# A change to a kernel

A Trainium2 kernel in raw Bass. Each change is traced through the code before it is run; then its result is given, and at the end why.

## The kernel

This version passes the check below. Parts that the changes do not touch are left out, as marked.

~~~python
import itertools
from contextlib import ExitStack
import concourse.bass as bass
from concourse import mybir
F32 = mybir.dt.float32
F32R = mybir.dt.float32r
BF16 = mybir.dt.bfloat16
I32 = mybir.dt.int32
U32 = mybir.dt.uint32
ALU = mybir.AluOpType
ACT = mybir.ActivationFunctionType
AX = mybir.AxisListType
P = 128
LN_EPS = 1e-5
H, E = 16, 8
G, J = 4, 4
NP = 3
PIECES_OF_ROWS = ((0, 0), (1, 0), (2, 0), (0, 1), (1, 1), (2, 1), (0, 2), (1, 2))
U = H // 2
SCALE = 1.0 / float(E) ** 0.5
CEILING = 30.0
CH = 16
END = ("y2", "lg", "ct")
PROJ = ("q2", "k2", "v2")
NORMS = ("nq", "nk")
SELF = ("qk1", "v1", "s1", "p1T", "y1", "x1T")
TURN = ("T0", "T1", "aT")
HALVES = ("k2", "qk1", "s1", "v2", "p1T", "y1")
SLOTS = {0: (("k2", "X"), ("q2", "Y")), 1: (("k2", "X"), ("qk1", "Y"), ("T0", "X"), ("T1", "Y")), 2: (("qk1", "Y"), ("aT", "X"), ("worst", "Y")),
         3: (("nk", "X"),), 4: (("nq", "X"), ("s1", "Y")), 5: (("v2", "X"), ("s1", "Y")), 6: (("v2", "X"),), 7: (("v1", "Y"),), 8: (("p1T", "X"),), 9: (("p1T", "X"),),
         10: (("y2", "Y"),), 11: (("y1", "X"),), 12: (("y1", "X"),), 14: (("ct", "X"),), 15: (("x1T", "Y"),)}
ORDER = tuple(dict.fromkeys(s for n in range(CH) for s in SLOTS.get(n, ())))
OPENING = (("qk1", -2, "Y"), ("k2", -1, "X"), ("s1", -2, "Y"), ("v2", -1, "X"), ("qk1", -1, "Z"), ("p1T", -2, "X"), ("v1", -2, "Y"),
           ("y1", -2, "X"), ("s1", -1, "Y"), ("x1T", -2, "X"), ("q2", -1, "X"), ("p1T", -1, "X"), ("v1", -1, "Y"), ("y1", -1, "X"),
           ("x1T", -1, "Y"))
DVE_OPENING = (("k2", -1), ("s1", -2), ("v2", -1), ("p1T", -2), ("v1", -2), ("y1", -2), ("y1_statistics", -2), ("s1", -1), ("x1", -2),
               ("x1T", -2), ("q2", -1), ("p1T", -1), ("v1", -1), ("y1", -1), ("y1_statistics", -1), ("x1", -1), ("x1T", -1))
EXP_BEFORE = {"qk1": 3, "s1": 6}
DVE_ORDER = ("outputs1", "early", "T0", "T1", "aT", "worst", "q2", "k2", "nk", "nq", "s1", "v2", "attended", "v1", "p1T", "outputs0", "y2", "y2_statistics", "lg", "y1",
             "y1_statistics", "x2", "x1", "x1T", "ct")
def parts(i, B):
    return ((END if 1 <= i <= B else ()) + (PROJ if 0 <= i + 1 < B else ()) + (NORMS if 0 <= i < B else ()) + (SELF if 0 <= i + 2 < B else ())
            + (("early",) if i == B - 1 else ()) + (TURN if i == B else ()) + (("worst",) if i == B else ())
            + (("attended",) if 1 <= i < B else ()) + (("outputs0",) if 0 <= i < B else ()) + (("outputs1",) if 1 <= i <= B else ())
            + (("x1", "y1_statistics") if 0 <= i + 2 < B else ()) + (("x2", "y2_statistics") if 1 <= i <= B else ()))
def fill_numbers(B):
    at, bank_of, count = {}, {}, {"X": 0, "Y": 0, "Z": 0}
    rounds = [(step, i, bank) for i in range(B + 1) for step, bank in ORDER if step in parts(i, B)]
    for step, i, bank in OPENING + tuple(rounds):
        count[bank] += 1
        at[step, i], bank_of[step, i] = count[bank], bank
    return at, bank_of
def wait_apart(eng, w, sem, count):
    if isinstance(count, int):
        eng.wait_ge(sem, count)
        return
    eng.compute_val(count)
    eng.wait_ge(w["sem"], w["n"])
    eng.wait_ge(sem, count)
def routing_buffers(sb, QT, NE):
    r = {n: sb(n, [P, QT, NE]) for n in ("rank", "position", "mine")}
    r["chosen"] = sb("chosen", [P, QT, NE], BF16)
    r.update({n: sb(n, [P, QT]) for n in ("top", "first", "slot_f")})
    r["slot"] = sb("slot", [P, QT], U32)
    return r
def choose(V, link, r, route, logits):
    QT, NE = r["rank"].shape[1:]
    link(V.tensor_reduce(r["top"][:], logits, AX.X, ALU.max))
    for n in range(QT):
        last = V.scalar_tensor_tensor(r["rank"][:, n], logits[:, n], r["top"][:, n:n + 1], route["rank"], ALU.is_equal, ALU.mult)
    link(last)
    link(V.tensor_reduce(r["first"][:], r["rank"][:], AX.X, ALU.max))
    return V.tensor_tensor(r["chosen"][:], r["rank"][:], r["first"][:].unsqueeze(2).broadcast_to([P, QT, NE]), ALU.is_equal)
def count_chosen(mm, bank, r, w):
    NE = r["rank"].shape[2]
    first, second = r["chosen"][:, 0], r["chosen"][:, 1]
    earlier, ones = w["counting"][:, 0], w["counting"][:, 1]
    mm(bank[:, 0:NE], earlier, first)
    mm(bank[:, NE:2 * NE], earlier, second, True, False)
    mm(bank[:, NE:2 * NE], ones, first, False, True)
    mm(bank[:, 2 * NE:3 * NE], ones, first, True, False)
    return mm(bank[:, 2 * NE:3 * NE], ones, second, False, True)
def place_chosen(V, link, r, w, counts):
    QT, NE = r["rank"].shape[1:]
    link(V.tensor_tensor(r["position"][:], counts[:, 0:QT * NE].rearrange("p (t e) -> p t e", t=QT),
                         w["next_slot"][:].unsqueeze(1).broadcast_to([P, QT, NE]), ALU.add))
    link(V.tensor_tensor(w["next_slot"][:], w["next_slot"][:], counts[:, QT * NE:(QT + 1) * NE], ALU.add))
    link(V.tensor_tensor(r["mine"][:], r["position"][:], r["chosen"][:], ALU.mult))
    link(V.tensor_reduce(r["slot_f"][:], r["mine"][:], AX.X, ALU.add))
    return V.tensor_copy(r["slot"][:], r["slot_f"][:])
EARLY = 5
def list_buffers(sb, NE, NT):
    NS = NT + NE - 1
    r = {n: sb(n, [P, NE]) for n in ("tokens", "tiles")}
    r["over"] = sb("over", [P, NE, NT])
    r["used"] = sb("used", [P, NE])
    for name, n in (("early", EARLY), ("late", NS - EARLY)):
        t = {k: sb(name + "_" + k, [P, NE]) for k in ("tiles", "start", "ends", "before", "jump")}
        t.update({k: sb(name + "_" + k, [P, n, NE]) for k in ("past", "jumps")})
# ... lines 100 to 106 left out
def tiles_over(V, link, r, c, tokens, tiles):
    NE, NT = r["over"].shape[1:]
    link(V.tensor_tensor(r["over"][:], tokens.unsqueeze(2).broadcast_to([P, NE, NT]),
                         c["steps"].unsqueeze(1).broadcast_to([P, NE, NT]), ALU.is_gt))
    return V.tensor_reduce(tiles, r["over"][:], AX.X, ALU.add)
def lay_out(V, link, c, t, ready, NT):
# ... lines 113 to 120 left out
    link(V.tensor_tensor(t["before"][:], t["tiles"][:], t["ends"][:], ALU.subtract))
# ... lines 122 to 127 left out
def list_early(V, link, w):
    r, c, t = w["list"], w["route_consts"], w["list"]["early"]
    NT = r["over"].shape[2]
    link(V.scalar_tensor_tensor(r["tokens"][:], w["next_slot"][:], float(1 - P), c["region"], ALU.add, ALU.subtract))
    V.tensor_copy(t["start"][:], c["region_tile"])
    link(tiles_over(V, link, r, c, r["tokens"][:], t["tiles"][:]))
    lay_out(V, link, c, t, w["early_ready"], NT)
    link(V.tensor_scalar(r["used"][:], t["ends"][:], float(EARLY), None, ALU.min))
    link(V.scalar_tensor_tensor(r["used"][:], t["before"][:], float(-EARLY), r["used"][:], ALU.max, ALU.add))
def list_late(V, link, w):
    r, c, t = w["list"], w["route_consts"], w["list"]["late"]
    NT = r["over"].shape[2]
    link(V.tensor_tensor(r["tokens"][:], w["next_slot"][:], c["region"], ALU.subtract))
    link(V.tensor_tensor(t["start"][:], c["region_tile"], r["used"][:], ALU.add))
    link(tiles_over(V, link, r, c, r["tokens"][:], r["tiles"][:]))
    link(V.tensor_tensor(t["tiles"][:], r["tiles"][:], r["used"][:], ALU.subtract))
    lay_out(V, link, c, t, w["list_ready"], NT)
def load_tile(sp, w, s, tile, landed):
    rows = w["slots"].rearrange("(s p) c -> p s c", p=P)
    sp.dma_start(w["experts_buffers"]["xs"][:, s, :], rows[:, bass.ds(tile, 1)].rearrange("p s c -> p (s c)")).then_inc(landed, 16)
def fill_up(eng, w, experts_, tiles, filled_up):
    NE, NT = w["list"]["over"].shape[1:]
    for e in experts_:
        start = e * (NT + 1) * P
        row = eng.value_load(w["list"]["next_slot"][0:1, e:e + 1], min_val=start, max_val=start + (NT + 1 - tiles) * P)
        eng.dma_start(w["slots"][bass.ds(row, tiles * P)].rearrange("(n p) c -> p n c", p=P),
                      w["empty"][:].unsqueeze(1).broadcast_to([P, tiles, w["empty"].shape[1]])).then_inc(filled_up, 16)
ROUTE_LINKS = 7
def attention(nc, ctx, w, io):
    B, S, D = io["x"].shape
    SC = io["ctxT"].shape[1] // B
    QT, KT = S // P, SC // P
    x_t = io["x"].rearrange("b (t p) d -> b p t d", p=P)
    at, bank_of = fill_numbers(B)
    def x1T_of(b):
        return w["x1T"][:, bass.ds(b, 1)].rearrange("p b s -> p (b s)")
    def sb(name, shape, dt=F32):
        return ctx.enter_context(nc.sbuf_tensor(name, shape, dt))
    def sem(name):
        return w["whole"].enter_context(nc.semaphore(name))
# ... lines 168 to 170 left out
    qkT1 = sb("qkT1", [P, 2, S])
    v1 = sb("v1", [P, QT, D])
    negmax1 = sb("negmax1", [P, QT])
    shift1 = sb("shift1", [P, QT])
    p1 = sb("p1", [P, QT, S])
    sum1 = sb("sum1", [P, QT])
    rsum1 = sb("rsum1", [P, QT])
    p1T = sb("p1T", [P, QT, S])
    bv_cols = sb("bv_cols", [P, P])
    wvo = sb("wvo", [P, 2, D])
# ... lines 181 to 184 left out
    rstd1 = sb("rstd1", [P, QT])
    x1 = sb("x1", [P, QT, D])
    ctxb = sb("ctxb", [P, SC])
    qsplit = sb("qsplit", [P, NP, S], BF16)
# ... lines 189 to 202 left out
    att_rows = sb("att_rows", [P, QT, E, H])
    aT = sb("aT", [P, S])
    t2 = sb("t2", [P, QT, D])
    st2 = sb("st2", [P, QT, 6])
# ... lines 207 to 212 left out
    NE = w["next_slot"].shape[1]
# ... lines 214 to 218 left out
    qd = nc.dram_tensor("q_parts", [NP, P, S], BF16).ap()
    step_of_numbers = sb("step_of_numbers", [P, QT, 4], I32)
    od = nc.dram_tensor("outputs_and_sums", [P, G, S], F32).ap()
    psS = ctx.enter_context(nc.psum_tensor("psS", [P, 2, J * S], F32))
    psO = ctx.enter_context(nc.psum_tensor("psO", [P, G, S], F32))
    psX = ctx.enter_context(nc.psum_tensor("psX", [P, 512], F32))
    psY = ctx.enter_context(nc.psum_tensor("psY", [P, 512], F32))
# ... lines 226 to 228 left out
    def filled_by(step, i):
        return filled[bank_of[step, i]], at[step, i]
    def taken_from(step, i):
        return taken[bank_of[step, i]], at[step, i]
# ... lines 233 to 253 left out
    worst = sb("worst", [P, 1])
# ... lines 255 to 258 left out
    ROWS = len(PIECES_OF_ROWS)
    QD_IN, QST_IN, KST_IN = 16, 6 * 16, ROWS * 16
    scores_done, probs_ready, pv_done, o_taken = (sem(n) for n in ("scores_done", "probs_ready", "pv_done", "o_taken"))
    block = w["block"]
    def load_q(eng, i, q, halves):
        eng.wait_ge(qd_in, QD_IN * (i + 2))
        for first in range(0, ROWS, NP):
            n = min(NP, ROWS - first)
            for half in halves:
                eng.dma_start(qst[16 * first + half:16 * (first + n):2, q, half].rearrange("p u s -> p (u s)"),
                              qd[0:n].rearrange("n (e h u) s -> h (n e) (u s)", h=2, u=U)[half]).then_inc(qst_in, 16)
    def rounds(eng, one):
        for i in range(B + 1):
            one(i, i % 2, parts(i, B))
    @block.sync
    def _(sp):
# ... lines 275 to 279 left out
        def load_next_x(i):
            if i + 4 < B:
                sp.wait_ge(*filled_by("v1", i))
                load_x(i + 4)
        def store_q(i):
            sp.wait_ge(qlow_ready, i + 2)
            sp.dma_start(qd.rearrange("n p s -> p n s"), qsplit[:]).then_inc(qd_in, 16)
        def move_k(i, q):
            sp.wait_ge(klow_ready, i + 2)
            for n, (_, piece) in enumerate(PIECES_OF_ROWS):
                sp.dma_start(kst[16 * n:16 * n + 16, q], ksplit[:, piece]).then_inc(kst_in, 16)
        def load_background():
            for dst, src in itertools.islice(background, 2):
                sp.dma_start(dst, src).then_inc(w["background_in"], 16)
# ... lines 294 to 301 left out
        sp.dma_start(*w["late_load"]).then_inc(w["late_in"], 16)
        sp.wait_ge(*filled_by("v2", -1))
        load_ctx(1)
        load_next_x(-2)
# ... lines 306 to 310 left out
        load_next_x(-1)
        def one(i, p, steps):
            if 0 < i + 3 < B:
                sp.wait_ge(xb_ready, i + 3)
# ... lines 315 to 330 left out
            if "k2" in steps:
# ... lines 332 to 337 left out
                load_q(sp, i, q, (0, 1))
                sp.wait_ge(*filled_by("v2", i))
                if i + 2 < B:
                    load_ctx(i + 2)
# ... lines 342 to 354 left out
    def _(pe):
        def mm_whole(out_, l, r, start=True, stop=True, **k):
            return nc.tensor.matmul(out_, l, r, start=start, stop=stop, **k)
        def mm_columns(out_, l, r, start=True, stop=True):
            for n in range(P // 32):
                last = mm_whole(out_[32 * n:32 * n + 32], l[:, 32 * n:32 * n + 32], r, start, stop,
                          tile_position=(0, 32 * n), skip_group_check=True)
            return last
        def turn_columns(out_, l, ident):
            return mm_columns(out_, l, ident)
        def step(name, i, p, half=None):
# ... lines 366 to 384 left out
            elif name == "s1":
# ... lines 386 to 389 left out
                if first:
                    pe.wait_ge(*taken_from("qk1", i))
                for n in halves:
                    last = mm(bank[:, n * S:(n + 1) * S], qkT1[:, 0, n * P:(n + 1) * P], qkT1[:, 1, :])
            elif name == "p1T":
                if first:
                    pe.wait_ge(*taken_from("s1", i))
                for kt in halves:
                    for n in range(QT):
                        last = turn(bank[:, kt * S + n * P:kt * S + (n + 1) * P],
                                                   p1[:, n, kt * P:(kt + 1) * P], w["ident"])
            elif name == "y1":
                if first:
                    pe.wait_ge(*taken_from("v1", i))
                for n in halves:
                    for kt in range(QT):
# ... lines 406 to 410 left out
            elif name == "q2":
                pe.wait_ge(*taken_from("x1T", i - 1))
                last = mm(bank[:, 0:S], w["wq2"][:], x1T_of(i + 1))
            elif name == "k2":
# ... lines 415 to 445 left out
            elif name == "aT":
                pe.wait_ge(*taken_from("T1", i))
                for n in range(QT):
                    last = nc.tensor.transpose(bank[:, n * P:(n + 1) * P], att_rows[:, n].rearrange("p e h -> p (e h)"), w["ident"])
# ... lines 450 to 467 left out
        def times_v(i, p, c):
            g, kt = c // KT, c % KT
            if c % 8 == 0 and (i > 0):
                pe.wait_ge(o_taken, 2 * i - 1 + c // 8)
            pe.wait_ge(probs_ready, CH * i + c + 1)
            for j in range(J):
                last = mm_whole(psO[32 * j:32 * j + 32, g, :], vaug[:, p, kt, G * g + j, :], p2[:, c % NP2, j * S:(j + 1) * S],
                          start=kt == 0, stop=kt == KT - 1, tile_position=(0, 32 * j), skip_group_check=True)
            last.then_inc(pv_done, 1)
        def one(i, p, steps):
            cross = 0 <= i < B
            for c in range(CH):
                if cross and c + 1 < CH:
                    scores(i, p, c + 1)
                if cross and c == CH - 1 and "k2" in steps:
                    scores(i + 1, 1 - p, 0)
                for name, _ in SLOTS.get(c, ()):
                    if name in steps:
                        step(name, i, p, int(any(name == earlier for n in range(c) for earlier, _ in SLOTS.get(n, ()))) if name in HALVES else None)
                if cross:
                    times_v(i, p, c)
# ... lines 489 to 501 left out
    def _(act):
        def projected(i):
            bank = ps[bank_of["qk1", i]]
            act.wait_ge(*filled_by("qk1", i))
            nc.scalar.activation(qkT1[:, 0, :], bank[:, 0:S], ACT.Identity, bias=w["bcol"][:, 0:1])
            nc.scalar.activation(qkT1[:, 1, :], bank[:, S:2 * S], ACT.Identity,
                                 bias=w["bcol"][:, 1:2]).then_inc(taken[bank_of["qk1", i]], 1)
        def exponentials(i):
            act.wait_ge(shift_ready, i + 3)
            for n in range(QT):
                last = nc.scalar.activation(p1[:, n, :], ps[bank_of["s1", i]][:, n * S:(n + 1) * S], ACT.Exp, scale=SCALE,
                                            bias=shift1[:, n:n + 1], accum_out=sum1[:, n:n + 1])
            last.then_inc(taken[bank_of["s1", i]], 1)
        def one(i, p, steps):
            cross = 0 <= i < B
            for c in range(CH):
# ... lines 518 to 545 left out
    def _(dve):
        V = nc.vector
        def read(name, i):
            dve.wait_ge(*filled_by(name, i))
            return ps[bank_of[name, i]]
        def took(name, i, ins):
            ins.then_inc(taken[bank_of[name, i]], 1)
        def split(name, i, dst, rest, n, bias, high_ready):
            bank = read(name, i)
            V.tensor_scalar(dst[:, 0, :], bank[:, 0:n], bias, None, ALU.add).then_inc(high_ready, 1)
            dve.wait_ge(high_ready, i + 2)
            took(name, i, V.scalar_tensor_tensor(rest[:], bank[:, 0:n], bias, dst[:, 0, :], ALU.add, ALU.subtract))
        def statistics(src, src_ready, st, st_ready, mv, mv_ready, ve, ve_ready, count):
            dve.wait_ge(src_ready, count)
            for n in range(QT):
                last = V.bn_stats(st[:, n, :], src[:, n, :])
            last.then_inc(st_ready, 1)
            wait_apart(dve, w, st_ready, count)
            for n in range(QT):
                last = V.bn_aggr(mv[:, n, :], st[:, n, :])
            last.then_inc(mv_ready, 1)
            dve.wait_ge(mv_ready, count)
            V.tensor_scalar(ve[:], mv[:, :, 1], LN_EPS, None, ALU.add).then_inc(ve_ready, 1)
        def outputs(half, count):
            dve.wait_ge(pv_done, count)
            V.tensor_copy(oS[:, 2 * half:2 * half + 2], psO[:, 2 * half:2 * half + 2]).then_inc(o_taken, 1)
        def step(name, i, p):
# ... lines 573 to 592 left out
            elif name == "y2":
# ... lines 594 to 599 left out
                dve.sem_inc(taken[bank_of[name, i]], 1)
            elif name == "y2_statistics":
                statistics(t2, t2_ready, st2, st2_ready, mv2, mv2_ready, ve2, ve2_ready, i)
            elif name == "s1":
                bank = read(name, i)
                V.tensor_reduce(negmax1[:], bank[:].rearrange("p (t k) -> p t k", t=QT), AX.X, ALU.max,
                                negate=True).then_inc(negmax_ready, 1)
                dve.wait_ge(negmax_ready, i + 3)
                V.tensor_scalar(shift1[:], negmax1[:], SCALE, None, ALU.mult).then_inc(shift_ready, 1)
            elif name == "nq":
                took(name, i, V.tensor_reduce(w["qnorm"][:, bass.ds(i, 1)], read(name, i)[:, 0:S], AX.X, ALU.max))
            elif name == "nk":
                took(name, i, V.tensor_reduce(w["knorm"][:, bass.ds(i, 1)], read(name, i)[:], AX.X, ALU.max))
            elif name == "p1T":
                bank = read(name, i)
                V.reciprocal(rsum1[:], sum1[:]).then_inc(rsum_ready, 1)
                took(name, i, V.tensor_copy(p1T[:].rearrange("p t d -> p (t d)"), bank[:]))
            elif name == "y1":
                bank = read(name, i)
                dve.wait_ge(xb_ready, i + 3)
# ... lines 620 to 625 left out
                dve.sem_inc(taken[bank_of[name, i]], 1)
            elif name == "y1_statistics":
                statistics(t1, t1_ready, st1, st1_ready, mv1, mv1_ready, ve1, ve1_ready, i + 3)
            elif name in ("T0", "T1"):
                n = int(name == "T1")
                T = read(name, i)[:].rearrange("p (h c) -> p h c", c=32)
                V.reciprocal(rden_rows[:, n, :], T[:, :, E]).then_inc(rden_rows_ready, 1)
                dve.wait_ge(rden_rows_ready, n + 1)
                took(name, i, V.tensor_tensor(att_rows[:, n].rearrange("p e h -> p h e"), T[:, :, 0:E],
                                           rden_rows[:, n, :].unsqueeze(2).broadcast_to([P, H, E]), ALU.mult))
            elif name == "aT":
                V.tensor_copy(aT[:], read(name, i)[:, 0:S]).then_inc(aT_ready, 1)
                dve.wait_ge(aT_ready, i)
                dve.sem_inc(taken[bank_of[name, i]], 1)
            elif name == "worst":
                bank = read(name, i)
                V.tensor_reduce(worst_all[:], bank[0:1, 0:P], AX.X, ALU.max).then_inc(worst_all_ready, 1)
                dve.wait_ge(worst_all_ready, 1)
                dve.sem_inc(taken[bank_of[name, i]], 1)
                V.tensor_scalar(w["unbounded"][:], worst_all[:], 0.98 * (CEILING / SCALE) ** 2, 0.0,
                                ALU.is_le, ALU.is_equal).then_inc(w["decided"], 1)
            elif name in ("lg", "ct"):
                links = [0 if name == "lg" else 4]
                def link(ins):
                    links[0] += 1
                    ins.then_inc(routed, 1)
                    dve.wait_ge(routed, (ROUTE_LINKS + 1) * (i - 1) + links[0])
                if name == "lg":
                    dve.wait_ge(mv2_ready, i)
                    for n in range(QT):
# ... lines 656 to 658 left out
                else:
# ... lines 660 to 666 left out
                    assert links[0] == ROUTE_LINKS + 1
            elif name == "attended":
                dve.wait_ge(att_in, 32 * i)
                V.reciprocal(rden[:], oT[:, 1]).then_inc(rden_ready, 1)
                dve.wait_ge(rden_ready, i)
                V.tensor_tensor(aT[:], oT[:, 0], rden[:], ALU.mult).then_inc(aT_ready, 1)
            elif name == "x1":
                dve.wait_ge(rstd1_ready, i + 3)
                if i > -2:
                    dve.wait_ge(x1b_ready, i + 2)
                for n in range(QT):
                    last = V.tensor_scalar(x1[:, n, :], t1[:, n, :], mv1[:, n, 0:1], rstd1[:, n:n + 1], ALU.subtract, ALU.mult)
                last.then_inc(x1_ready, 1)
            elif name == "x2":
                dve.wait_ge(rstd2_ready, i)
                if i >= 2:
# ... lines 683 to 685 left out
                last.then_inc(x2_ready, 1)
            elif name == "early":
                list_early(V, list_link, w)
            elif name == "outputs0":
                if i >= 1:
                    dve.wait_ge(o_out, 16 * i)
                outputs(0, CH * i + 8)
            elif name == "outputs1":
                outputs(1, CH * i)
                if i == B:
                    V.tensor_tensor(prod[:], w["qnorm"][:], w["knorm"][:], ALU.mult).then_inc(norms_ready, 1)
                    dve.wait_ge(norms_ready, 1)
                    V.tensor_reduce(worst[:], prod[:], AX.X, ALU.max).then_inc(worst_ready, 1)
            elif name == "x1T":
                took(name, i, V.tensor_copy(x1T_of(i + 2), read(name, i)[:, 0:S]))
        def x1b_of(b):
            return w["x1b"][:, bass.ds(b, 1)].rearrange("p b t d -> p (b t) d")
        links_of_list = [0]
        def list_link(ins):
            links_of_list[0] += 1
            ins.then_inc(listed, 1)
            dve.wait_ge(listed, links_of_list[0])
        def one(i, p, steps):
            for name in DVE_ORDER:
                if name in steps:
                    step(name, i, p)
        dve.wait_ge(w["sem"], w["n"])
# ... lines 713 to 728 left out
    def _(pool):
        Q = nc.gpsimd
        def rows_and_bias(i):
            pool.wait_ge(xrow_in, 16 * (i + 3))
            if i > -2:
                pool.wait_ge(t1_ready, i + 2)
            Q.tensor_tensor(xb[:], xrow[:], w["bo1"][:].unsqueeze(1).broadcast_to([P, QT, D]), ALU.add).then_inc(xb_ready, 1)
        def pieces_of_q(i):
            pool.wait_ge(*taken_from("q2", i))
            Q.tensor_copy(qsplit[:, 1, :], qrest[:]).then_inc(qmid_ready, 1)
            pool.wait_ge(qmid_ready, i + 2)
            Q.tensor_tensor(qsplit[:, 2, :], qrest[:], qsplit[:, 1, :], ALU.subtract).then_inc(qlow_ready, 1)
        def pieces_of_k(i):
            pool.wait_ge(*taken_from("k2", i))
            Q.tensor_copy(ksplit[:, 1, :], krest[:]).then_inc(kmid_ready, 1)
            pool.wait_ge(kmid_ready, i + 2)
            Q.tensor_tensor(ksplit[:, 2, :], krest[:], ksplit[:, 1, :], ALU.subtract).then_inc(klow_ready, 1)
        def square_of_q(i):
            if i >= 0:
                pool.wait_ge(*filled_by("nq", i))
            Q.tensor_tensor(sq[:], qsplit[:, 0, :], qsplit[:, 0, :], ALU.mult).then_inc(sq_ready, 1)
        def square_of_k(i):
            if i >= 0:
                pool.wait_ge(*filled_by("nk", i))
            Q.tensor_tensor(sk[:], ksplit[:, 0, :], ksplit[:, 0, :], ALU.mult).then_inc(sk_ready, 1)
        def root1(i):
            pool.wait_ge(ve1_ready, i + 3)
            Q.tensor_tensor(rstd1[:], ve1[:], half[:], ALU.pow).then_inc(rstd1_ready, 1)
        def x1_and_bias(i):
            pool.wait_ge(x1_ready, i + 3)
            Q.tensor_tensor(x1b_of(i + 2), x1[:], w["bo2"][:].unsqueeze(1).broadcast_to([P, QT, D]), ALU.add).then_inc(x1b_ready, 1)
        def one(i, p, steps):
            if "qk1" in steps:
                rows_and_bias(i)
            if "k2" in steps:
                pieces_of_q(i)
                pieces_of_k(i)
            if i > 1 and "y2" in steps:
                scatter(i - 1)
            if "k2" in steps:
                if "s1" in steps:
                    pool.wait_ge(shift_ready, i + 3)
                square_of_q(i)
                square_of_k(i)
            if i > 1 and "y2" in steps:
                pool.wait_ge(w["scattered"], 32 * (i - 1))
                Q.tensor_tensor(numbers, numbers, step_of_numbers[:], ALU.add).then_inc(tokens_ready, 1)
            if "y2" in steps:
                pool.wait_ge(ve2_ready, i)
                Q.tensor_tensor(rstd2[:], ve2[:], half[:], ALU.pow).then_inc(rstd2_ready, 1)
            if "qk1" in steps:
                root1(i)
                x1_and_bias(i)
        def scatter(i):
            pool.wait_ge(slots_ready, i)
            pool.wait_ge(tokens_ready, i)
            pool.wait_ge(x2_ready, i)
            for n in range(QT):
                Q.indirect_dma_start(out=w["slots"], out_offset=bass.IndirectOffsetOnAxis(ap=r["slot"][:, n:n + 1], axis=0),
                                     in_=x2s[:, n, :], in_offset=None).then_inc(w["scattered"], 16)
        def x1b_of(b):
            return w["x1b"][:, bass.ds(b, 1)].rearrange("p b t d -> p (b t) d")
        Q.memset(half[:], -0.5).then_inc(half_set, 1)
        Q.memset(qst[:].rearrange("p b h u s -> p (b h u s)").bitcast(F32), 0.0).then_inc(qst_cleared, 1)
        Q.memset(vaug[:, :, :, :, 2 * E:32], 0.0).then_inc(vaug_cleared, 1)
        Q.memset(vaug[:, :, :, :, E:2 * E], 1.0).then_inc(vaug_cleared, 1)
        Q.memset(w["empty"][:, 0:D], 0.0).then_inc(w["empty_ready"], 1)
        Q.iota(w["empty"][:, D:D + 4].bitcast(I32), [[0, 4]], base=B * S, channel_multiplier=1).then_inc(w["empty_ready"], 1)
        numbers = x2s[:, :, D:D + 4].bitcast(I32)
        Q.iota(numbers, [[P, QT], [0, 4]], base=0, channel_multiplier=1).then_inc(tokens_ready, 1)
        Q.iota(step_of_numbers[:], [[0, QT], [0, 4]], base=S, channel_multiplier=0)
        pool.wait_ge(w["sem"], w["n"])
        rows_and_bias(-2)
        pieces_of_k(-1)
        square_of_k(-1)
        root1(-2)
        x1_and_bias(-2)
        rows_and_bias(-1)
        pieces_of_q(-1)
        square_of_q(-1)
        root1(-1)
        x1_and_bias(-1)
        Q.memset(w["experts_buffers"]["hid"][:], 0.0).then_inc(w["hid_cleared"], 1)
        rounds(pool, one)
        pool.wait_ge(filled_up, 16 * NE)
        scatter(B)
def exact_attention(nc, ctx, w, io):
    B, S, D = io["x"].shape
    SC = io["ctxT"].shape[1] // B
    QT, KT = S // P, SC // P
    CHUNKS, MAXIMA = G * KT, H * QT
    def sb(name, shape, dt=F32):
        return ctx.enter_context(nc.sbuf_tensor(name, shape, dt))
    def sem(name):
        return w["whole"].enter_context(nc.semaphore("e_" + name))
    ctxb = sb("e_ctxb", [P, SC])
    qsplit = sb("e_qsplit", [P, 2, S], F32R)
    ksplit = sb("e_ksplit", [P, 2, SC], F32R)
# ... lines 827 to 834 left out
    att = sb("e_att", [P, QT, E, H])
    aT = sb("e_aT", [P, S])
    t2 = sb("e_t2", [P, QT, D])
    st2 = sb("e_st2", [P, QT, 6])
# ... lines 839 to 844 left out
    NE = w["next_slot"].shape[1]
# ... lines 846 to 848 left out
    qd = nc.dram_tensor("e_q_parts", [2, P, S], F32).ap()
    kd = nc.dram_tensor("e_k_parts", [2, P, SC], F32).ap()
    md = nc.dram_tensor("e_m_parts", [H, 2, S], F32).ap()
    psS = ctx.enter_context(nc.psum_tensor("e_psS", [P, 2, J * S], F32))
    psO = ctx.enter_context(nc.psum_tensor("e_psO", [P, G, S], F32))
    psX = ctx.enter_context(nc.psum_tensor("e_psX", [P, 512], F32))
    psY = ctx.enter_context(nc.psum_tensor("e_psY", [P, 512], F32))
    vaug_cleared, start = sem("vaug_cleared"), sem("batch_may_start")
    names = ("q2", "k2", "v2", "mT", "T0", "T1", "aT", "y2", "x2T", "lg", "ct")
    done = {n: sem(n + "_done") for n in names}
    took = {n: sem(n + "_taken") for n in names}
# ... lines 860 to 868 left out
    CLEARED = 7
    entered, left = sem("engines_entered"), sem("engines_left")
    ENGINES = 5
# ... lines 872 to 886 left out
    def rows_of(parts, j):
        return parts.rearrange("(e h g m) s -> h m e g s", h=2, e=E, g=G)[j % 2, j // 2]
    @block.sync
    def _(sp):
        def one(b):
            sp.dma_start(ctxb[:], io["ctxT"][:, bass.ds(b * SC, SC)]).then_inc(ctx_in, 16)
            sp.wait_ge(took["k2"], b + 1)
            sp.dma_start(kd.rearrange("c p s -> p c s"), ksplit[:].bitcast(F32)).then_inc(kd_in, 16)
            sp.wait_ge(took["q2"], b + 1)
            sp.dma_start(qd.rearrange("c p s -> p c s"), qsplit[:].bitcast(F32)).then_inc(qd_in, 16)
            sp.wait_ge(kd_in, 16 * (b + 1))
# ... lines 898 to 913 left out
        def finish():
            sp.wait_ge(next_ready, 1)
            fill_up(sp, w, range(NE), 1, filled_up)
            sp.wait_ge(filled_up, 16 * NE)
            sp.wait_ge(w["early_ready"], 4)
            for s in range(EARLY):
                tile = sp.value_load(w["list"]["early"]["tile_at"][0:1, s:s + 1], min_val=0, max_val=w["list_end"])
                load_tile(sp, w, s, tile, early_in)
            sp.wait_ge(early_in, 16 * EARLY)
        for_batches(sp, one, finish=finish)
    @block.tensor
    def _(pe):
        def mm(out_, l, r, start_=True, stop=True, **k):
            return nc.tensor.matmul(out_, l, r, start=start_, stop=stop, **k)
        def one(b):
            x1T_b = w["x1T"][:, bass.ds(b, 1)].rearrange("p b s -> p (b s)")
            pe.wait_ge(ctx_in, 16 * (b + 1))
            mm(psY[:], w["wk2"][:], ctxb[:]).then_inc(done["k2"], 1)
            mm(psX[:, 0:S], w["wq2"][:], x1T_b).then_inc(done["q2"], 1)
            pe.wait_ge(took["q2"], b + 1)
            for t in range(KT):
                last = mm(psX[:, t * D:(t + 1) * D], ctxb[:, t * P:(t + 1) * P], w["wv2"][:])
            last.then_inc(done["v2"], 1)
            pe.wait_ge(took["k2"], b + 1)
            pe.wait_ge(took["v2"], b + 1)
            pe.wait_ge(kst_in, 192 * (b + 1))
            pe.wait_ge(qst_in, 192 * (b + 1))
# ... lines 941 to 963 left out
            for n, (name, bank) in enumerate((("T0", psX), ("T1", psY))):
                for g in range(G):
                    last = nc.tensor.transpose(bank[:, g * P:(g + 1) * P], oS[:, g, n * P:(n + 1) * P], w["ident"])
                last.then_inc(done[name], 1)
            pe.wait_ge(took["T1"], b + 1)
            for n in range(QT):
                last = nc.tensor.transpose(psX[:, n * P:(n + 1) * P], att[:, n].rearrange("p e h -> p (e h)"), w["ident"])
            last.then_inc(done["aT"], 1)
            pe.wait_ge(took["aT"], b + 1)
            for n in range(QT):
                last = mm(psY[:, n * D:(n + 1) * D], aT[:, n * P:(n + 1) * P], w["wo2"][:])
            last.then_inc(done["y2"], 1)
            pe.wait_ge(x2_ready, b + 1)
            for n in range(QT):
# ... lines 978 to 980 left out
            for n in range(QT):
                last = mm(psY[:, NE * n:NE * (n + 1)], x2T[:, n * P:(n + 1) * P], w["router"][:])
            last.then_inc(done["lg"], 1)
            pe.wait_ge(chosen_ready, b + 1)
            count_chosen(mm, psX, r, w).then_inc(done["ct"], 1)
        for_batches(pe, one)
    @block.scalar
    def _(act):
        def one(b):
            for c in range(CHUNKS):
                if c >= 2:
                    act.wait_ge(pv_done, CHUNKS * b + c - 1)
                act.wait_ge(scores_done, CHUNKS * b + c + 1)
                nc.scalar.activation(p2[:, c % 2, :], psS[:, c % 2, :], ACT.Exp, scale=SCALE).then_inc(probs_ready, 1)
        for_batches(act, one)
    @block.vector
    def _(dve):
        V = nc.vector
        def prepare():
            V.memset(kst[96:128].rearrange("p g s -> p (g s)").bitcast(F32), 1.0).then_inc(start, 1)
            V.memset(qst[:].rearrange("p g j s -> p (g j s)").bitcast(F32), 0.0).then_inc(start, 1)
            V.tensor_copy(w["next_slot"][:], w["route_consts"]["region"]).then_inc(start, 1)
        LINKS = 8 + ROUTE_LINKS
        def one(b):
            links = [0]
            def link(ins):
                links[0] += 1
                ins.then_inc(step_done, 1)
                wait_apart(dve, w, step_done, LINKS * b + links[0])
            def read(name, bank):
                dve.wait_ge(done[name], b + 1)
                return bank
            def split(name, dst, bank, n, bias):
                read(name, bank)
                link(V.tensor_scalar(dst[:, 0, :], bank[:, 0:n], bias, None, ALU.add))
                V.scalar_tensor_tensor(dst[:, 1, :], bank[:, 0:n], bias, dst[:, 0, :].bitcast(F32),
                                       ALU.add, ALU.subtract).then_inc(took[name], 1)
            split("k2", ksplit, psY, SC, w["bcol"][:, 3:4])
            split("q2", qsplit, psX, S, w["bcol"][:, 2:3])
            V.tensor_tensor(vaug[:, :, :, 0:E], read("v2", psX)[:].rearrange("p (t h e) -> p t h e", t=KT, h=H),
                            w["bv2"][:].rearrange("p (h e) -> p h e", h=H).unsqueeze(1).broadcast_to([P, KT, H, E]),
                            ALU.add).then_inc(took["v2"], 1)
            for n in range(MAXIMA):
                g, j, t = n // (J * QT), n // QT % J, n % QT
# ... lines 1025 to 1032 left out
            for n, (name, bank) in enumerate((("T0", psX), ("T1", psY))):
                T = read(name, bank)[:].rearrange("p (h c) -> p h c", c=32)
                link(V.reciprocal(rden[:, n, :], T[:, :, E]))
                V.tensor_tensor(att[:, n].rearrange("p e h -> p h e"), T[:, :, 0:E], rden[:, n, :].unsqueeze(2).broadcast_to([P, H, E]),
                                ALU.mult).then_inc(took[name], 1)
            V.tensor_copy(aT[:], read("aT", psX)[:, 0:S]).then_inc(took["aT"], 1)
            link(V.tensor_tensor(t2[:], read("y2", psY)[:, 0:QT * D].rearrange("p (t d) -> p t d", t=QT),
                                 w["x1b"][:, bass.ds(b, 1)].rearrange("p b t d -> p (b t) d"), ALU.add))
# ... lines 1041 to 1052 left out
            choose(V, link, r, w["route_consts"],
                   read("lg", psY)[:, 0:NE * QT].rearrange("p (t e) -> p t e", t=QT)).then_inc(chosen_ready, 1)
            place_chosen(V, link, r, w, read("ct", psX)).then_inc(slots_ready, 1)
            assert links[0] == LINKS
            dve.wait_ge(w["scattered"], 32 * (b + 1 + B))
            dve.sem_inc(start, 1)
        def finish():
            V.tensor_copy(w["list"]["next_slot"][:], w["next_slot"][0:1]).then_inc(next_ready, 1)
            steps = [0]
            def link(ins):
                steps[0] += 1
                ins.then_inc(listed, 1)
                dve.wait_ge(listed, steps[0])
            list_early(V, link, w)
            list_late(V, link, w)
        for_batches(dve, one, prepare, finish)
    @block.gpsimd
    def _(pool):
        Q = nc.gpsimd
        def prepare():
            pool.wait_ge(w["scattered"], 32 * B)
            Q.memset(vaug[:, :, :, E:32], 0.0).then_inc(vaug_cleared, 1)
            pool.wait_ge(vaug_cleared, 1)
            Q.memset(vaug[:, :, :, E:E + 1], 1.0).then_inc(start, 1)
            Q.memset(half[:], -0.5).then_inc(start, 1)
            Q.iota(numbers, [[P, QT], [0, 4]], base=-S, channel_multiplier=1).then_inc(start, 1)
            Q.iota(step_of_numbers[:], [[0, QT], [0, 4]], base=S, channel_multiplier=0).then_inc(start, 1)
        def one(b):
            Q.tensor_tensor(numbers, numbers, step_of_numbers[:], ALU.add).then_inc(tokens_ready, 1)
            pool.wait_ge(ve2_ready, b + 1)
            Q.tensor_tensor(rstd2[:], ve2[:], half[:], ALU.pow).then_inc(rstd2_ready, 1)
            wait_apart(pool, w, slots_ready, b + 1)
            pool.wait_ge(tokens_ready, b + 1)
            for n in range(QT):
                Q.indirect_dma_start(out=w["slots"], out_offset=bass.IndirectOffsetOnAxis(ap=r["slot"][:, n:n + 1], axis=0),
                                     in_=x2s[:, n, :], in_offset=None).then_inc(w["scattered"], 16)
        for_batches(pool, one, prepare)
def experts_buffers(nc, ctx, w, NS, D, F):
    FC = w["down"].shape[2]
    def sb(name, shape, dt=F32):
        return ctx.enter_context(nc.sbuf_tensor(name, shape, dt))
    return {"xs": sb("xs", [P, NS, D + 4]), "xsT": sb("xsT", [P, 2, P]), "silu": sb("silu", [P, 2, F]), "hid": sb("hid", [P, 2, FC * P]),
            "hidT": sb("hidT", [P, 2, FC, P]), "t3": sb("t3", [P, 3, D]), "st3": sb("st3", [P, 2, 6]), "mv3": sb("mv3", [P, 3, 2]),
            "ve3": sb("ve3", [P, 3]), "rstd3": sb("rstd3", [P, 3]), "y3": sb("y3", [P, NS, D]), "half3": sb("half3", [P, 1]),
            "warm": sb("warm", [P, 1])}
def experts(nc, ctx, w, io):
    out = io["out"].rearrange("b s d -> (b s) d")
    NTOK, D = out.shape
    NT, NE, F = NTOK // P, w["gu"].shape[1], w["gu"].shape[2] // 2
    NS = NT + NE - 1
    FC = w["down"].shape[2]
    tail = F - (FC - 1) * P
    def sem(name):
        return w["whole"].enter_context(nc.semaphore("x_" + name))
    def number_of(name, s):
        table, n = ("early", s) if s < EARLY else ("late", s - EARLY)
        return w["list"][table][name][0:1, n:n + 1]
    xs, xsT, silu, hid, hidT, t3, st3, mv3, ve3, rstd3, y3, half3, warm = (
        w["experts_buffers"][n] for n in ("xs", "xsT", "silu", "hid", "hidT", "t3", "st3", "mv3", "ve3", "rstd3", "y3", "half3", "warm"))
    psG = ctx.enter_context(nc.psum_tensor("psG", [P, 2, 512], F32))
    psU = ctx.enter_context(nc.psum_tensor("psU", [P, 2, 512], F32))
    psY = ctx.enter_context(nc.psum_tensor("psYs", [P, 2, 512], F32))
    psX = ctx.enter_context(nc.psum_tensor("psXs", [P, 512], F32))
    psH = ctx.enter_context(nc.psum_tensor("psH", [P, 512], F32))
    RING = len(w["tile_in"])
# ... lines 1118 to 1126 left out
    def _(dve):
        V = nc.vector
        def hidden(s):
            dve.wait_ge(silu_ready, s + 1)
            if s >= 2:
                dve.wait_ge(hT_done, s - 1)
            V.tensor_tensor(hid[:, s % 2, 0:F], silu[:, s % 2, :], psU[:, s % 2, 0:F], ALU.mult).then_inc(hid_ready, 1)
        def normed(s):
            dve.wait_ge(rstd3_ready, s + 1)
            V.tensor_scalar(y3[:, s], t3[:, s % 3], mv3[:, s % 3, 0:1], rstd3[:, s % 3:s % 3 + 1],
                            ALU.subtract, ALU.mult).then_inc(y3_ready, 1)
        def summed(s):
            q = s % 3
            dve.wait_ge(y_done, s + 1)
            dve.wait_ge(tile_in[s % RING], 16 * (s // RING + 1))
            V.tensor_tensor(t3[:, q], psY[:, s % 2, 0:D], xs[:, s, 0:D], ALU.add).then_inc(t3_ready, 1)
            dve.wait_ge(t3_ready, s + 1)
            V.bn_stats(st3[:, s % 2], t3[:, q]).then_inc(st3_ready, 1)
            dve.wait_ge(st3_ready, s + 1)
            V.bn_aggr(mv3[:, q], st3[:, s % 2]).then_inc(mv3_ready, 1)
            dve.wait_ge(mv3_ready, s + 1)
            V.tensor_scalar(ve3[:, q:q + 1], mv3[:, q, 1:2], LN_EPS, None, ALU.add).then_inc(ve3_ready, 1)
# ... lines 1149 to 1157 left out
        def mm(out_, l, r, start=True, stop=True):
            return nc.tensor.matmul(out_, l, r, start=start, stop=stop)
        which = [pe.alloc_register(f"expert_of_tile{n}") for n in range(3)]
        def turned(s):
            pe.wait_ge(tile_in[s % RING], 16 * (s // RING + 1))
            if s >= 1:
                pe.wait_ge(xT_taken, s)
            nc.tensor.transpose(psX[:, 0:P], xs[:, s, 0:D], w["ident"]).then_inc(xT_done, 1)
        def gate_and_up(s):
            e = pe.snap(which[s % 3], min_val=0, max_val=NE - 1)
            pe.wait_ge(xT_taken, s + 1)
            if s >= 2:
                pe.wait_ge(hid_ready, s - 1)
            for n, bank in ((0, psG), (1, psU)):
                last = mm(bank[:, s % 2, 0:F], xsT[:, s % 2, :], w["gu"][:, bass.ds(e, 1), n * F:(n + 1) * F].rearrange("k e n -> k (e n)"))
            last.then_inc(gu_done, 1)
        def hidden_turned(s):
            pe.wait_ge(hid_ready, s + 1)
            if s >= 1:
                pe.wait_ge(hT_taken, s)
            for n in range(FC):
                last = nc.tensor.transpose(psH[:, n * P:(n + 1) * P], hid[:, s % 2, n * P:(n + 1) * P], w["ident"])
            last.then_inc(hT_done, 1)
        def brought_down(s):
            e = pe.snap(which[s % 3], min_val=0, max_val=NE - 1)
            pe.wait_ge(hT_taken, s + 1)
            if s >= 2:
                pe.wait_ge(t3_ready, s - 1)
            for n in range(FC):
                k = P if n < FC - 1 else tail
                last = mm(psY[:, s % 2, 0:D], hidT[0:k, s % 2, n, :], w["down"][0:k, bass.ds(e, 1), n, :].rearrange("k e n -> k (e n)"),
                          start=n == 0, stop=n == FC - 1)
            last.then_inc(y_done, 1)
# ... lines 1191 to 1212 left out
        def turned(s):
            act.wait_ge(xT_done, s + 1)
            if s >= 2:
                act.wait_ge(gu_done, s - 1)
            nc.scalar.activation(xsT[:, s % 2, :], psX[:, 0:P], ACT.Identity).then_inc(xT_taken, 1)
# ... lines 1218 to 1233 left out
    def _(sp):
        sp.wait_ge(w["background_in"], 16 * len(w["background"]))
        sp.wait_ge(w["list_ready"], 2)
        sp.wait_ge(w["scattered"], 32 * NT // 2)
        for s in range(EARLY, NS):
            tile = sp.value_load(number_of("tile_at", s), min_val=0, max_val=w["list_end"])
            if s >= RING:
                sp.wait_ge(tile_in[s % RING], 16 * (s // RING))
            load_tile(sp, w, s, tile, tile_in[s % RING])
        sp.wait_ge(stored, 16 * NS)
    @block.gpsimd
    def _(pool):
        Q = nc.gpsimd
# ... lines 1247 to 1259 left out
def decoder_layer(nc, x, xT, ctxT, first_weights, weights, late_weights, bias_rows, gate_up, down, out):
    B, S, D = x.shape
    NT = B * S // P
    NE, F = down.shape[0], down.shape[1]
    NS = NT + NE - 1
    io = {"x": x, "xT": xT, "ctxT": ctxT, "out": out}
    with ExitStack() as whole:
        def sb(name, shape, dt=F32):
            return whole.enter_context(nc.sbuf_tensor(name, shape, dt))
        w = {"heads": sb("heads", [P, P], BF16)}
        route = {}
        def columns(tile, parts_):
            at = 0
            for into, name, n in parts_:
                into[name] = tile[:, at:at + n]
                at += n
            assert at == tile.shape[1]
# ... lines 1277 to 1290 left out
        w["x1T"] = sb("x1T", [P, B, S])
# ... lines 1292 to 1294 left out
        w["scattered"] = whole.enter_context(nc.semaphore("rows_scattered"))
# ... lines 1296 to 1298 left out
        w["slots"] = nc.dram_tensor("slots", [(NE * (NT + 1) + 1) * P, D + 4], F32).ap()
        w["first_loads"] = [(first_sb[:], first_weights)]
        w["late_load"] = (late_sb[:], late_weights)
        w["late_in"] = whole.enter_context(nc.semaphore("late_weights_in"))
# ... lines 1303 to 1306 left out
        w["decided"] = whole.enter_context(nc.semaphore("decided"))
        w["first_in"] = whole.enter_context(nc.semaphore("first_weights_in"))
# ... lines 1309 to 1313 left out
        w["sem"] = whole.enter_context(nc.semaphore("weights_in"))
        w["list_end"] = NE * (NT + 1)
        w["early_ready"] = whole.enter_context(nc.semaphore("early_list_ready"))
        w["tile_in"] = [whole.enter_context(nc.semaphore(f"x_tile_in{n}")) for n in range(8)]
        w["hid_cleared"] = whole.enter_context(nc.semaphore("x_hid_cleared"))
        w["background_in"] = whole.enter_context(nc.semaphore("background_in"))
        w["empty_ready"] = whole.enter_context(nc.semaphore("empty_ready"))
        w["list_ready"] = whole.enter_context(nc.semaphore("list_ready"))
# ... lines 1322 to 1330 left out
def _laid_out(x, ctx_1024, **inputs):
    import numpy as np
    plain = np.ascontiguousarray
    B, S, D = x.shape
    NE, F, _ = inputs["L0_ffn_gate_w"].shape
    NT = B * S // P
    out = {"x": plain(x), "xT": plain(x.reshape(B * S, D).T), "ctxT": plain(ctx_1024.reshape(-1, D).T)}
    W = lambda layer, n: inputs[f"L0_{layer}_W{n}"]
# ... lines 1339 to 1351 left out
    out["weights"] = np.concatenate(
        [W("attn", "v").T, W("attn", "o"), W("xattn", "q")[:, by_pair], W("xattn", "k")[:, by_pair], W("xattn", "v")]
        + f32(by_pair[:, None] // E == by_pair[None, :] // E,
              p[:, None] < p[None, :],
              np.ones((P, P)),
              np.tile(np.arange(NE) * (NT + 1) * P, (P, 1)),
              np.tile(np.arange(NE) * (NT + 1), (P, 1)),
              np.tile(np.arange(NE, 0, -1), (P, 1)),
              np.ones((P, NE)),
              np.tile(np.arange(NT) * P, (P, 1)),
              np.tile(np.arange(NT + NE - 1), (P, 1))), axis=1)
# ... lines 1363 to 1369 left out
def kernel(**inputs):
    import numpy as np
    import concourse.bacc as bacc
    from concourse.bass_utils import run_bass_kernel_spmd
    nc = bacc.Bacc("TRN2", target_bir_lowering=False, num_devices=1)
    arrays = _laid_out(**{k: np.asarray(v) for k, v in inputs.items()})
    args = {n: nc.dram_tensor(n, a.shape, mybir.dt.from_np(a.dtype), kind="ExternalInput").ap() for n, a in arrays.items()}
    shape = inputs["x"].shape
    out = nc.dram_tensor("out", shape, F32, kind="ExternalOutput").ap()
    decoder_layer(nc, out=out, **args)
    r = run_bass_kernel_spmd(nc, [arrays], core_ids=[0])
    return r.results[0]["out"]
~~~

## The check

Each version is built for the chip and then run in the instruction-level simulator with its race detector on. The run must end, and the outputs must be finite and agree with the reference within bounds. A version can fail by a data race, a semaphore race, a deadlock, NaN or inf, wrong values, a read of memory that it has not written, or a refusal by the build. The simulator fills memory that was never written with NaN and refuses most reads of bytes that still belong to an earlier tile. The race detector takes semaphore waits and drains, with what follows from them, as order. Queue order serves between TensorE's matmuls and transposes, except in the row-tile case below; on another engine it does not order a compute instruction's write after an earlier compute instruction's read, whatever the distance. It also counts as data races, when nothing orders them, two engines on one PSUM bank and 32-partition quadrant, reads included; two matmuls from different row tiles of one tiling mode into one bank and quadrant; and two Pool instructions in which different Q7 cores both read or both write the same 16 partitions, the cores being counted from each operand's start partition. A wait on an engine's compute instruction covers its earlier compute instructions. Most reads of SBUF or PSUM bytes last written under another tensor's name are refused, padding included.

## Change 1, to the kernel above

~~~diff
--- before.py
+++ after.py
@@ -28,7 +28,7 @@
 HALVES = ("k2", "qk1", "s1", "v2", "p1T", "y1")
 SLOTS = {0: (("k2", "X"), ("q2", "Y")), 1: (("k2", "X"), ("qk1", "Y"), ("T0", "X"), ("T1", "Y")), 2: (("qk1", "Y"), ("aT", "X"), ("worst", "Y")),
          3: (("nk", "X"),), 4: (("nq", "X"), ("s1", "Y")), 5: (("v2", "X"), ("s1", "Y")), 6: (("v2", "X"),), 7: (("v1", "Y"),), 8: (("p1T", "X"),), 9: (("p1T", "X"),),
-         10: (("y2", "Y"),), 11: (("y1", "X"),), 12: (("y1", "X"),), 14: (("ct", "X"),), 15: (("x1T", "Y"),)}
+         10: (("y1", "X"),), 11: (("y1", "X"),), 12: (("y2", "Y"),), 14: (("x1T", "Y"),), 15: (("ct", "X"),)}
 ORDER = tuple(dict.fromkeys(s for n in range(CH) for s in SLOTS.get(n, ())))
 OPENING = (("qk1", -2, "Y"), ("k2", -1, "X"), ("s1", -2, "Y"), ("v2", -1, "X"), ("qk1", -1, "Z"), ("p1T", -2, "X"), ("v1", -2, "Y"),
            ("y1", -2, "X"), ("s1", -1, "Y"), ("x1T", -2, "X"), ("q2", -1, "X"), ("p1T", -1, "X"), ("v1", -1, "Y"), ("y1", -1, "X"),
@@ -36,8 +36,8 @@
 DVE_OPENING = (("k2", -1), ("s1", -2), ("v2", -1), ("p1T", -2), ("v1", -2), ("y1", -2), ("y1_statistics", -2), ("s1", -1), ("x1", -2),
                ("x1T", -2), ("q2", -1), ("p1T", -1), ("v1", -1), ("y1", -1), ("y1_statistics", -1), ("x1", -1), ("x1T", -1))
 EXP_BEFORE = {"qk1": 3, "s1": 6}
-DVE_ORDER = ("outputs1", "early", "T0", "T1", "aT", "worst", "q2", "k2", "nk", "nq", "s1", "v2", "attended", "v1", "p1T", "outputs0", "y2", "y2_statistics", "lg", "y1",
-             "y1_statistics", "x2", "x1", "x1T", "ct")
+DVE_ORDER = ("outputs1", "early", "T0", "T1", "aT", "worst", "q2", "k2", "nk", "nq", "s1", "v2", "attended", "v1", "p1T", "outputs0", "y1", "y1_statistics", "y2", "x1",
+             "y2_statistics", "lg", "x1T", "x2", "ct")
 def parts(i, B):
     return ((END if 1 <= i <= B else ()) + (PROJ if 0 <= i + 1 < B else ()) + (NORMS if 0 <= i < B else ()) + (SELF if 0 <= i + 2 < B else ())
             + (("early",) if i == B - 1 else ()) + (TURN if i == B else ()) + (("worst",) if i == B else ())
~~~

### Trace

1. The diff, hunk by hunk.
 - `SLOTS`: chunk 10 changes from `y2` (Y) to `y1` (X). Chunk 11 keeps `y1` (X). Chunk 12 changes from `y1` (X) to `y2` (Y). Chunk 14 changes from `ct` (X) to `x1T` (Y), and chunk 15 from `x1T` (Y) to `ct` (X). It touches TensorE issue order, `ORDER`, and the numbers from `fill_numbers`.
 - `DVE_ORDER`: the tail after `outputs0` was `y2, y2_statistics, lg, y1, y1_statistics, x2, x1, x1T, ct`. It is now `y1, y1_statistics, y2, x1, y2_statistics, lg, x1T, x2, ct`. It touches the times of the `taken[...]` increments, `t1`, `t2`, `ve1_ready`, `ve2_ready`, `rstd1_ready` and `rstd2_ready`. No buffer, shape or operand changes.

2. Do the fill numbers still match? In a full middle round, old X order ends `v2, p1T, y1, ct` and old Y order ends `s1, v1, y2, x1T`. The new global order is `p1T, y1, y2, x1T, ct`. Filtered by bank it gives X `p1T, y1, ct` and Y `v1, y2, x1T`. `at` and `bank_of` are therefore the same for every step.

3. Do the increments of `taken` come in that order? Vector's new tail gives X: `p1T`, `y1`, `ct`; and Y: `v1`, `y2`, `x1T`. Both agree with step 2, so no wait on `taken` changes meaning. `y1` is in `HALVES`: chunk 10 is half 0 and chunk 11 is half 1, consecutive, and the first half still waits `taken_from("v1", i)`, filled at chunk 7.

4. TensorE's `q2` reads `x1T_of(i + 1)` after `taken_from("x1T", i - 1)`. The copy in round i-1 writes `x1T_of(i + 1)`, and its position relative to `ct` does not matter to this wait. The TensorE bodies for `y2`, `x1T` and `ct` are left out; nothing is claimed from them.

5. Moving `x1` ahead of `y2_statistics` is the remaining question: who supplies what `x1` waits for? `x1` begins with `dve.wait_ge(rstd1_ready, i + 3)`. The only increment is in Pool's `root1`: `Q.tensor_tensor(rstd1[:], ve1[:], half[:], ALU.pow).then_inc(rstd1_ready, 1)`, after `pool.wait_ge(ve1_ready, i + 3)`. `ve1_ready` comes from `y1_statistics`, which the new order puts before `x1`, so that input exists.

6. Pool's own sequence in `one` is printed whole. After the squares it runs, under `if "y2" in steps`, `pool.wait_ge(ve2_ready, i)` and the `rstd2` power, and only afterwards, under `if "qk1" in steps`, `root1(i)` and `x1_and_bias(i)`. The wait on `ve2_ready` therefore stands in front of `root1`. A wait blocks the later instructions of the same queue, and the diff leaves this text unchanged.

7. `ve2_ready` is raised by `statistics(t2, ..., ve2_ready, i)`, in Vector's `y2_statistics`. In the new order that follows `x1`.

8. First trips by number. Opening: `root1(-2)` and `root1(-1)` bring `rstd1_ready` to 2. Round 0: `1 <= i <= B` fails in `parts`, so `y2` and `y2_statistics` are absent. Pool skips the `ve2_ready` wait, `root1(0)` waits for `ve1_ready` 3 and raises `rstd1_ready` to 3, and Vector's `x1` at i=0 needs 3. Round 0 closes.

9. Round 1: `END` is present because 1 <= 1 <= B, and `SELF` and `x1` are present when 3 < B. Vector runs `y1`, `y1_statistics` (`ve1_ready` 4), `y2`, then `x1`, which waits for `rstd1_ready >= 4`; the value is 3. Pool stands at `pool.wait_ge(ve2_ready, 1)`; the value is 0. The increment to 1 lies in `y2_statistics`, behind Vector's `x1`. The increment to 4 lies in `root1(1)`, behind Pool's wait. Neither can move.

10. Could B be too small for round 1 to hold both? B comes from the input shape, which is not printed. `load_x(i + 4)` under `i + 4 < B` and the `i > 1` and `i >= 2` branches are written for several batches, and B=4 already suffices. Could another engine raise either semaphore? The printed ScalarE lines of `attention` raise only `taken`; some of its lines are left out, but the producers of `rstd1` and `ve2` are the printed Pool and Vector instructions.

11. Did the former order avoid this? `y2`, `y2_statistics` came before `x1`, so Pool received `ve2_ready` 1, passed on to `root1(1)`, and Vector's `x1` got its 4. A middle round i=2 in the new version would have the same cycle (needs `rstd1_ready` 5 and `ve2_ready` 2), and the last round i=B has no `x1`; neither is reached.

12. The remaining moves: `x2` after `x1T` waits for `rstd2_ready` i, which comes from Pool after `y2_statistics`; alone it would be satisfiable. No new race appears in the printed lines.

13. Weighing: bank numbering and `taken` counts hold. The cycle Vector `x1` → Pool `root1` → Pool's `ve2_ready` wait → Vector `y2_statistics` depends on no timing and closes in the first round holding both steps. The forecast is a stall in round 1, before any output is written.

Verdict before the run: it deadlocks (chance of passing: 3 in 100).

### Result

The version deadlocked.

~~~text
DeadlockException: Deadlock detected!
simulate(): machine quiescent with 43 timeline(s) still parked — deadlock:
  core 0 I-1228: parked on SemWait { wait: SyncWait { sync_type: semaphore, id: 148, ant_name: Some("x1_ready"), wait_mode: sem_ge_imm, wait_value: Some(4), wait_reg: None }, receive_overhead_ns: 29 }
  core 0 I-147: parked on SemWait { wait: SyncWait { sync_type: semaphore, id: 128, ant_name: Some("xb_ready"), wait_mode: sem_ge_imm, wait_value: Some(5), wait_reg: None }, receive_overhead_ns: 0 }
  core 0 I-3588: parked on SemWait { wait: SyncWait { sync_type: semaphore, id: 182, ant_name: Some("scores_done"), wait_mode: sem_ge_imm, wait_value: Some(33), wait_reg: None }, receive_overhead_ns: 4 }
[cut]
~~~

## Trying a fix

Step 9 found this. The printed `x1_ready` 4 fits the `x1T` of round 1 on TensorE (likely its left-out body), starved by Vector's `x1`; `scores_done` 33 is 16 * 2 + 1, behind it. `xb_ready` 5 belongs to round 2. The message is cut. Pool must run `root1` before its `ve2_ready` wait.

~~~diff
--- before.py
+++ after.py
@@ -774,10 +774,10 @@
                 pool.wait_ge(w["scattered"], 32 * (i - 1))
                 Q.tensor_tensor(numbers, numbers, step_of_numbers[:], ALU.add).then_inc(tokens_ready, 1)
+            if "qk1" in steps:
+                root1(i)
+                x1_and_bias(i)
             if "y2" in steps:
                 pool.wait_ge(ve2_ready, i)
                 Q.tensor_tensor(rstd2[:], ve2[:], half[:], ALU.pow).then_inc(rstd2_ready, 1)
-            if "qk1" in steps:
-                root1(i)
-                x1_and_bias(i)
         def scatter(i):
             pool.wait_ge(slots_ready, i)
~~~

`root1(i)` now needs only `y1_statistics`, and `x1_and_bias(i)` only `x1`; both precede `y2_statistics` on Vector. Vector needs `rstd2_ready` only at `x2`, later still. No count changes, and the buffers keep their waits. The remaining risk is a race hidden so far: `x1T` now enters bank Y before `ct`, and the left-out bodies of `y2` and `lg` may have leaned on the old order. Chance of passing: 84 in 100.

The patched version passed the check.

The run confirms that the stall is gone and that the feared race in bank Y did not show; the patched version was not run on a chip. The patch cures the cycle and keeps the whole change. It places Pool's `rstd2` power behind its `x1_ready` wait. "Pool must run `root1`" first is too strong: in `DVE_ORDER`, `y2_statistics` before `x1` also breaks the cycle (read from the code, not run). The `x1T` reading guessed at left-out lines. The printed part of the message shows neither Vector's wait on `rstd1_ready` nor Pool's on `ve2_ready`; the cycle rests on the printed code and on the pass of the patched version.

## Why change 1 failed

The deciding rule is that an in-order queue cannot pass its own wait; the code gives the order of the waits. Before the change, `y2_statistics` stood before `x1` in `DVE_ORDER`. The Trainium skill's "PSUM — Partial Sum Buffer" calls the VectorE and GpSimdE queues strict FIFO, and its hang page names unsatisfiable waits as a cause, so a chip would hang too (not run).

The trace in hindsight. The trace's forecast was right. Steps 6 to 9 decided it, and they hold.

Step 10 left the batch count open. The printed wait that fits `xb_ready` 5, with Vector held in round 1, is the sync engine's at i=2 under `0 < i + 3 < B`, so B likely exceeds 5. Step 10 also rested partly on left-out ScalarE lines, and step 4 left the `y2`, `x1T` and `ct` bodies of TensorE unread. The patched version keeps the new chunk and Vector orders, and its pass bears out steps 2, 3 and 12 in the simulator. No second fault showed.

To carry over. When steps are reordered on one engine, take each moved step's wait to the engine that answers it, and check that no earlier wait on that engine needs, directly or through further engines, a step now placed behind the moved one. Do it for each kind of round in which both steps exist; here round 0 has no such cycle and round 1 has it.
